# Four-layer network: spiking attention followed by three normalised convolutions

A Trainium2 kernel in Tile, and a series of changes to it. Each change is traced through the code, then its result is given.

Layers 0 and 1 leave their frames in DRAM, and `layers23` then walks 4 frames of 22 pairs (43 window tiles, 85 windows of 8 rows) in one software pipeline of 88 + 25 iterations. Iteration n issues `load` on `nc.sync` five pairs ahead, rescales and rounds the input on gpsimd, scalar and vector, and runs `layer2` for pair n, whose result goes into the ring `x3` of 26 pairs. Halo rows are copied between neighbouring windows of `x3` by DMAs on `nc.gpsimd`, and `layer3` reads a pair 25 iterations after `layer2` wrote it. `norm3` is a generator stepped twice per iteration; it turns the statistics in `st3` into the weights `band`, the edge value `zero` and the offset `const` of a frame. The framework derives semaphores and slot waits from the tile accesses, while `tc.issue_after` only adds queue order.

## The inputs

The reference program's inputs, by name, type and shape:

~~~text
x: float32 [4, 8, 512, 512]
L0_conv_Wq: float32 [512, 512]
L0_conv_bnq_g: float32 [512]
L0_conv_bnq_b: float32 [512]
L0_conv_bnq_m: float32 [512]
L0_conv_bnq_v: float32 [512]
L0_conv_Wk: float32 [512, 512]
L0_conv_bnk_g: float32 [512]
L0_conv_bnk_b: float32 [512]
L0_conv_bnk_m: float32 [512]
L0_conv_bnk_v: float32 [512]
L0_conv_Wv: float32 [512, 512]
L0_conv_bnv_g: float32 [512]
L0_conv_bnv_b: float32 [512]
L0_conv_bnv_m: float32 [512]
L0_conv_bnv_v: float32 [512]
L0_conv_Wp: float32 [512, 512]
L0_conv_bnp_g: float32 [512]
L0_conv_bnp_b: float32 [512]
L0_conv_bnp_m: float32 [512]
L0_conv_bnp_v: float32 [512]
L0_conv_bias_table: float32 [1023, 8]
L0_conv_gate_scale: float32 [512]
L0_conv_gate_shift: float32 [512]
L1_conv_w: float32 [8, 1, 13, 13]
L2_conv_weight: float32 [8, 8, 3, 3]
L2_conv_bias: float32 [8]
L3_conv_weight: float32 [8, 8, 3, 3]
L3_conv_bias: float32 [8]
~~~

## The kernel

This version passes the check below. Parts that the changes do not touch are left out, as marked.

~~~python
import math
from contextlib import ExitStack
import numpy as np
import concourse.bass as bass
import concourse.tile as tile
from concourse import bass_isa, mybir
from concourse._compat import with_exitstack
from concourse.masks import make_identity
F32 = mybir.dt.float32
BF16 = mybir.dt.bfloat16
F16 = mybir.dt.float16
F32R = mybir.dt.float32r
AF = mybir.ActivationFunctionType
ALU = mybir.AluOpType
AX = mybir.AxisListType
PSUM = bass.MemoryType.PSUM
P = 128
T, B, N, D, H = 4, 8, 512, 512, 8
DH = D // H
NC = N // P
G = 4
PAIR = B // G
EPS = 1e-5
MAX_Q = 127.0
ROUND = 12582912.0
K1, R1 = 13, 6
PH, NV = 4, D // 4
# ... lines 28 to 30 left out
SHIFTS = 4
# ... lines 32 to 34 left out
W_IN, W_STEP, W_ALL = 8, 6, 85
N_PAIRS = (W_ALL + 3) // 4
W2_N = 2 * N_PAIRS - 1
HALF = P // 2
LAG = 3
RING = 23 + LAG
def place(q):
    p, c = divmod(q, 4)
    return p, c // 2, (c % 2) ^ (c // 2)
def windows(k):
    p, j = divmod(k, 2)
    every = [(a, 4 * p + 2 * j + (a ^ j)) for a in range(2)]
    return [(a, q) for a, q in every if q < W_ALL]
def valid(q):
    return 0 if q == 0 else 1, W_IN if q == W_ALL - 1 else W_IN - 1
BN = [f"L0_conv_bn{n}_{s}" for n in "qkvp" for s in "gbmv"]
COLS = BN + ["L0_conv_gate_scale", "L0_conv_gate_shift"]
def shape_constants():
    p = np.arange(P)
    block = (p[:, None] // DH == p[None, :] // DH).astype(np.float32)
    mask2 = np.zeros((2, W_IN, B, W2_N, 2), np.float32)
    for k in range(W2_N):
        for a, q in windows(k):
            mask2[a, slice(*valid(q)), :, k] = 1
    group = p % B // PAIR
    ind = (group[:, None] == np.arange(G)).astype(np.float32)
    same = (group[:, None] == group[None, :]).astype(np.float32)
    slide = np.zeros((K1, PH, W1_IN + W1_OUT - 1, PH), np.float32)
    for d in range(K1):
# ... lines 64 to 76 left out
def network(ctx: ExitStack, tc: tile.TileContext, i: dict, out: bass.AP):
# ... lines 78 to 81 left out
    const = ctx.enter_context(tc.tile_pool(name="const", bufs=1))
    small = ctx.enter_context(tc.tile_pool(name="small", bufs=2))
    n_c = i["c128"].shape[1] - SHIFTS * M1
    c128 = const.tile([P, n_c], F32, name="c128")
    nc.gpsimd.dma_start(c128, i["c128"][:, :n_c])
    at = 0
    def part(n):
        nonlocal at
        at += n
        return c128[:, at - n : at]
    block, same, ind = part(P), part(P), part(G)
    mask2 = part(W2_N * 2)
    ident = const.tile([P, P], F32, name="ident")
    make_identity(nc, ident)
    n_half = PAIR * N * 2
    avg = const.tile([P, P], F32, name="avg")
    nc.vector.memset(avg, 1.0 / n_half)
    avg_quarter = const.tile([P, P], F32, name="avg_quarter")
    nc.vector.memset(avg_quarter, 0.5 / n_half)
    avg_same = const.tile([P, P], F32, name="avg_same")
    nc.vector.tensor_scalar_mul(avg_same, same, 1.0 / n_half)
    neg_half = const.tile([P, 4 * G], F32, name="neg_half")
    nc.vector.memset(neg_half, -0.5)
    def group_steps(stats, n_groups, n, mask, weights, psum, name, n_each=D // 2, bufs=2):
        mean, m2 = stats[:, :, :, 1], stats[:, :, :, 2]
        gs = [P, n_groups]
        buf = small.tile([P, n_groups, n], F32, tag="gbuf", name=f"gbuf_{name}")
        part_sum = small.tile(gs, F32, tag="gsum", name=f"gsum_{name}")
        m = small.tile(gs, F32, tag=f"gmean_{bufs}", name=f"gmean_{name}", bufs=bufs)
        r = small.tile(gs, F32, tag=f"grstd_{bufs}", name=f"grstd_{name}", bufs=bufs)
        masks = mask.unsqueeze(1).to_broadcast([P, n_groups, n]) if mask is not None else None
        def over_partitions(src):
            nc.vector.tensor_reduce(part_sum, src, AX.X, ALU.add)
            yield
            ps = psum.tile(gs, F32, tag="misc", name=f"gps_{name}")
            nc.tensor.matmul(ps, lhsT=weights, rhs=part_sum, start=True, stop=True)
            yield
            return ps
        if mask is None:
            nc.vector.tensor_copy(m, (yield from over_partitions(mean)))
        else:
            nc.vector.tensor_mul(buf, mean, masks)
            nc.vector.tensor_copy(m, (yield from over_partitions(buf)))
        nc.vector.tensor_sub(buf, mean, m.unsqueeze(2).to_broadcast([P, n_groups, n]))
        nc.vector.tensor_mul(buf, buf, buf)
        nc.vector.scalar_tensor_tensor(
            buf, m2, 1.0 / n_each, buf, op0=ALU.mult, op1=ALU.add
        )
        if mask is not None:
            nc.vector.tensor_mul(buf, buf, masks)
        nc.vector.tensor_scalar_add(r, (yield from over_partitions(buf)), EPS)
        nc.gpsimd.tensor_tensor(r, r, neg_half[:, :n_groups], op=ALU.pow)
        return m, r
    def group_stats(*args, **kwargs):
        steps = group_steps(*args, **kwargs)
        while True:
            try:
                next(steps)
            except StopIteration as end:
                return end.value
    r1 = const.tile([P, G, T], F32, name="r1")
    mr1 = const.tile([P, G, T], F32, name="mr1")
    st1 = [const.tile([P, T, PAIR, NC, 2, 6], F32, name=f"st1_{g}") for g in range(G)]
    band1d = tc.dram_tile([K1_P, B * SHIFTS * M1], F32, name="band1d")
    def norm1(g, psum):
        m, r = group_stats(
            st1[g].rearrange("p t b c k (h z) -> p t (b c k h) z", z=3), T, PAIR * NC * 4, None,
            avg_quarter, psum, f"x1_{g}", n_each=D // 4,
        )
        nc.vector.tensor_copy(r1[:, g, :], r)
        nc.vector.tensor_mul(mr1[:, g, :], m, r)
    with ExitStack() as s:
        layer0(s, tc, i, x_in, x1d, ident, block, avg, group_stats, st1, norm1, band1d)
    def pool(name, bufs=1, **where):
        return tc.tile_pool(name=name, bufs=bufs, reuse_waits="tile", **where)
    late = ctx.enter_context(pool("late", side="right"))
    st2 = late.tile([P, T, B, W1_N // 2 // N_PS1, 6], F32, name="st2")
    m2 = late.tile([P, T, G], F32, name="m2")
    r2 = late.tile([P, T, G], F32, name="r2")
    most = late.tile([P, G], F32, name="most")
    early = {
        "x": ctx.enter_context(pool("x2", 6, side="right")),
        "u": ctx.enter_context(pool("u2", 4, side="right")),
        "y": ctx.enter_context(pool("y2", 2, side="right")),
        "o": ctx.enter_context(pool("o3", 10, side="right")),
    }
    with ExitStack() as s:
        ps_1 = s.enter_context(pool("ps_2", space=PSUM))
        layer1 = Layer1(s, tc, i, x1d, x2d, avg, group_stats, r1, mr1, st2, m2, r2, most, band1d, ps_1, pool)
        layer1.group(0)
# ... lines 172 to 176 left out
        layer1.next_norm(G - 1)
    with ExitStack() as s:
        layers23(
            s, tc, x2d, out, ident, ind, mask2, avg_same, group_steps, m2, r2, most, w23, early, pool
        )
def layer0(s, tc, i, x_in, x1d, ident, block, avg, group_stats, st1, norm1, band1d):
    nc = tc.nc
    half_scale = 0.5 / math.sqrt(D)
    ps_mm = s.enter_context(tc.tile_pool(name="ps_mm", bufs=2, space=PSUM))
    ps_b = s.enter_context(tc.tile_pool(name="ps_b", bufs=2, space=PSUM))
    ps_1 = s.enter_context(tc.tile_pool(name="ps_1", bufs=1, space=PSUM))
    wpool = s.enter_context(tc.tile_pool(name="w0", bufs=1))
    wT = {n: wpool.tile([P, NC, D], F32, name=f"w_{n}") for n in "vkq"}
    c_twice = {n: wpool.tile([P, D], F32, name=f"c2_{n}") for n in "vkp"}
    toep = [wpool.tile([P, H, NC * P + N - P], BF16, name=f"toep_{j}") for j in range(3)]
    wpT = [wpool.tile([P, NC, D], F32R, name=f"wp_{j}") for j in range(2)]
    cols = wpool.tile([P, len(COLS), NC], F32, name="cols")
    a_half = wpool.tile([P, 4, NC], F32, name="a_half")
    c_half = wpool.tile([P, 4, NC], F32, name="c_half")
    xp = s.enter_context(tc.tile_pool(name="x0", bufs=10))
    small0 = s.enter_context(tc.tile_pool(name="s0", bufs=4))
    x1p = s.enter_context(tc.tile_pool(name="x1p", bufs=2))
    state = s.enter_context(tc.tile_pool(name="state", bufs=1))
    work = s.enter_context(tc.tile_pool(name="work", bufs=1))
    def load_weights(n):
        nc.scalar.dma_start(wT[n], i[f"wT_{n}"].rearrange("(c p) e -> p c e", p=P))
    nc.scalar.dma_start(cols.rearrange("p a b -> p (a b)"), i["cols"])
    bn = cols[:, :16, :].rearrange("p (n s) c -> p n s c", s=4)
    ones = wpool.tile([P, P], F32, name="ones")
    nc.vector.memset(ones, 1.0)
    def batch_norms():
        neg_half = wpool.tile([P, 4, NC], F32, name="nh0")
        nc.vector.memset(neg_half, -0.5)
        nc.vector.tensor_scalar_add(a_half, bn[:, :, 3, :], EPS)
        nc.gpsimd.tensor_tensor(a_half, a_half, neg_half, op=ALU.pow)
        nc.vector.tensor_mul(a_half, a_half, bn[:, :, 0, :])
        nc.vector.tensor_scalar_mul(a_half, a_half, 0.5)
        c = c_half[:, :3, :]
        nc.vector.scalar_tensor_tensor(
            c, bn[:, :3, 2, :], -1.0, a_half[:, :3, :], op0=ALU.mult, op1=ALU.mult
        )
        nc.vector.scalar_tensor_tensor(
            c, bn[:, :3, 1, :], 0.5, c, op0=ALU.mult, op1=ALU.add
        )
    def along_free(cols):
        ps = ps_mm.tile([P, D], F32, tag="mm", name="ps_free")
        for c in range(NC):
            diag = work.tile([P, P], F32, tag="diag", name="diag", bufs=2)
            nc.vector.tensor_scalar_mul(diag, ident, cols[:, c : c + 1])
            nc.tensor.matmul(
                ps[:, c * P : (c + 1) * P], lhsT=ones, rhs=diag, start=True, stop=True
            )
        return ps
    def phases(x):
        return x.rearrange("p (v g) -> p g v", g=PH)
    def prepare_in(n):
        j = "qkvp".index(n)
        scale = along_free(a_half[:, j, :])
        for k in range(NC):
            nc.vector.tensor_mul(wT[n][:, k, :], wT[n][:, k, :], scale)
        return nc.scalar.mul(c_twice[n], along_free(c_half[:, j, :]), 2.0).ins
    def prepare_bias():
        n_u = toep[0].shape[2]
        table = i["table"]
        hankel = state.tile([P, 2, n_u], F32, tag="h_o", name="hankel")
        rest = state.tile([P, 2, n_u], F32, tag="h_p", name="rest")
# ... lines 243 to 253 left out
    def load_out():
        wp32 = work.tile([P, NC, D], F32, tag="so", name="wp32")
        nc.scalar.dma_start(wp32, i["wT_p"].rearrange("(c p) e -> p c e", p=P))
        return wp32
    def prepare_out(wp32):
        gate_scale, gate_shift = cols[:, 16, :], cols[:, 17, :]
        shift = ps_1.tile([P, NC], F32, tag="misc", name="shift")
# ... lines 261 to 271 left out
        nc.vector.tensor_mul(c, c, a_half[:, 3, :])
        nc.vector.scalar_tensor_tensor(c, bn[:, 3, 1, :], 0.5, c, op0=ALU.mult, op1=ALU.add)
        nc.scalar.mul(
            c_twice["p"].rearrange("p (g v) -> p g v", g=PH), phases(along_free(c)), 2.0
        )
        scale = work.tile([P, D], F32, tag="v", name="scale_p", bufs=3)
        nc.scalar.copy(scale, along_free(a_half[:, 3, :]))
        for k in range(NC):
            wp = work.tile([P, D], F32, tag="v", name="wp_k", bufs=3)
# ... lines 281 to 287 left out
    def load_x(b, t, name):
        got = []
        for c in range(NC):
            xt = xp.tile([P, D], F32, tag="x", name=f"{name}_{b}_{t}_{c}")
            nc.sync.dma_start(xt, x_in[t, b, c * P : (c + 1) * P, :])
            got.append(xt)
        return got
    def count(xt, stats, pair):
        for c in range(NC):
            nc.vector.bn_stats(stats[:, pair, c, :], xt[c])
    def norm_of(g, t, stats):
        return group_stats(
            stats.rearrange("p b c (h z) -> p (b c h) z", z=3).unsqueeze(1), 1, PAIR * NC * 2,
            None, avg, ps_1, f"x0_{g}_{t}", bufs=2 * T + 1,
        )
    def new_stats(g, t):
        return small0.tile([P, PAIR, NC, 6], F32, tag="st0", name=f"st0_{g}_{t}")
    def fire(v, h, t, c_col, spikes):
        nc.vector.tensor_scalar(spikes, v, 1.0, None, op0=ALU.is_ge)
        if t < T - 1:
            nc.vector.scalar_tensor_tensor(v, v, 1.0, v, op0=ALU.is_lt, op1=ALU.mult)
            if c_col is None:
                nc.scalar.mul(h, v, 0.5)
            else:
                nc.scalar.activation(h, v, AF.Identity, bias=c_col, scale=0.5)
    def neuron_q(ps, c, t, spikes):
        a_col, c_col = a_half[:, 0, c : c + 1], c_half[:, 0, c : c + 1]
        h = h_of["q"][:, c, :]
        v = work.tile([P, N], F32, tag="v", name="v_q", bufs=3)
        if t == 0:
            nc.vector.tensor_scalar(v, ps, a_col, c_col, op0=ALU.mult, op1=ALU.add)
        else:
            nc.vector.scalar_tensor_tensor(v, ps, a_col, h, op0=ALU.mult, op1=ALU.add)
        fire(v, h, t, c_col, spikes)
    def potential(ps, n, c, t):
        before = c_twice[n] if t == 0 else h_of[n][:, c, :]
        v = work.tile([P, D], F32, tag="v", name=f"v_{n}", bufs=3)
        op = nc.vector.scalar_tensor_tensor(v, before, 0.5, ps, op0=ALU.mult, op1=ALU.add)
        potentials.append(op.ins)
        return v
    def keep(v, n, c, t):
        if t < T - 1:
            h = h_of[n][:, c, :]
            nc.vector.scalar_tensor_tensor(h, v, 1.0, v, op0=ALU.is_lt, op1=ALU.mult)
            nc.gpsimd.tensor_add(h, h, c_twice[n])
    def transposed(xt, k, m, r):
        ps = ps_1.tile([P, N], F32, tag="xT", name="ps_xT", bufs=2)
        for c in range(NC):
            nc.tensor.transpose(
                ps[:, c * P : (c + 1) * P], xt[c][:, k * P : (k + 1) * P], ident
            )
        xk = work.tile([P, N], F32, tag="xn", name="xn", bufs=6)
        nc.vector.tensor_scalar(xk, ps, m, r, op0=ALU.subtract, op1=ALU.mult)
        return xk
    def new_spikes():
        return {
            "q": work.tile([P, NC, N], F16, tag="q", name="q"),
            "k": work.tile([P, NC, D], BF16, tag="k", name="k"),
            "v": work.tile([P, NC, D], BF16, tag="vtok", name="vtok"),
        }
    def project_in(n, c, xn, got, t):
        ps = ps_mm.tile([P, D], F32, tag="mm", name="ps_in")
# ... lines 350 to 360 left out
    def attend(got, t):
        q, k, v = got["q"], got["k"], got["v"]
        kv = ps_1.tile([P, NC, P], F32, tag="misc", name="ps_kv")
# ... lines 364 to 370 left out
        kvb = work.tile([P, NC, P], F16, tag="kvb", name="kvb")
        nc.vector.tensor_mul(kvb, kv, block.unsqueeze(1).to_broadcast([P, NC, P]))
        spikes = work.tile([P, NC, N], F32R, tag="so", name="so")
        for j in range(NC):
            pa = ps_1.tile([P, N], F32, tag="pa", name="ps_a")
            pb = ps_b.tile([P, N], F32, tag="pb", name="ps_b")
# ... lines 377 to 394 left out
            w = work.tile([P, N], F32, tag="v", name="v_o", bufs=3)
# ... lines 396 to 404 left out
    def project_out(so, c, xt, b, t):
        dst = x1d[t][b]
        last = D + 2 * R1 - 1
        ps = ps_mm.tile([P, D], F32, tag="mm", name="ps_out")
# ... lines 409 to 415 left out
        x1 = x1p.tile([P, PH, X1_U], F32, tag="x1", name=f"x1s_{b}_{t}_{c}")
# ... lines 417 to 448 left out
    def statistics(g, t, pair, xt):
        key = g, t
        if pair == 0:
            norms[key] = new_stats(g, t)
        count(xt, norms[key], pair)
        if pair == PAIR - 1:
            norms[key] = norm_of(g, t, norms[key])
    def transpose(n, k):
        if n <= last:
            b, t = steps[n]
            xns.setdefault(n, []).append(transposed(xs[n], k, *norms[b // PAIR, t]))
            if k == NC - 1:
                del xs[n]
    def load(n):
        if n <= last:
            xs[n] = load_x(*steps[n], "x")
# ... lines 465 to 476 left out
    h_of = {n: state.tile([P, NC, N], F32, tag=f"h_{n}", name=f"h_{n}") for n in "vkq"}
    for n in range(-1, last + 1):
# ... lines 479 to 518 left out
        if n < 0:
# ... lines 520 to 524 left out
            for name in "op":
                h_of[name] = state.tile([P, NC, N], F32, tag=f"h_{name}", name=f"h_{name}")
def bands1(tc, i, band1d, psum, work, state):
    nc = tc.nc
    n_w, n_c = K1 + 2 * (PH - 1), i["c13"].shape[1]
    both = work.tile([K1, n_c + B * n_w], F32, tag="q", name="c13")
# ... lines 531 to 536 left out
    band = state.tile([K1_P, B, SHIFTS, M1], F32, tag="h_q", name="band1")
# ... lines 538 to 540 left out
    for r0 in range(0, W1_OUT, n_r):
        ps = psum.tile([K1_P, n_r, B, n_s], F32, tag="mm", name="ps_band")
# ... lines 543 to 559 left out
class Layer1:
    def __init__(
        self, s, tc, i, x1d, x2d, avg, group_stats, r1, mr1, st2, m2, r2, most, band1d, ps_1, pool
    ):
# ... lines 564 to 574 left out
        self.band = wpool.tile([K1_P, B, SHIFTS, M1], F32, name="band1")
        nc.sync.dma_start(self.band.rearrange("p c s m -> p (c s m)"), band1d)
        self.eye = wpool.tile([K1_P, SHIFTS, M1], F32, name="eye")
# ... lines 578 to 581 left out
        taps = wpool.tile([K1, B, K1], F32, name="taps")
        nc.sync.dma_start(taps, i["w1"].rearrange("k (c d) -> k c d", c=B))
        rows = wpool.tile([K1, B], F32, name="w1_rows")
        nc.vector.tensor_reduce(rows, taps, AX.X, ALU.add)
        ones = wpool.tile([K1, P], F32, name="ones")
        nc.vector.memset(ones, 1.0)
        ps = ps_1.tile([P, B], F32, tag="misc", name="ps_sum")
        nc.tensor.matmul(ps, lhsT=ones, rhs=rows, start=True, stop=True)
        self.w_sum = wpool.tile([P, B], F32, name="w_sum")
        nc.vector.tensor_copy(self.w_sum, ps)
    def image(self, g, b, t, off):
# ... lines 593 to 597 left out
        xt = self.xp.tile([K1_P, W1_N, X1_U], F32, tag="x", name=f"x1_{b}_{t}")
# ... lines 599 to 607 left out
        bt = self.bp.tile([K1_P, SHIFTS, M1], F32, tag="bt", name=f"bt_{b}_{t}")
# ... lines 609 to 612 left out
        xo = self.op.tile([P, n_half // N_PS1, N_PS1 * NV], F32, tag="xo", name=f"xo1_{b}_{t}")
        for a in range(n_half // N_PS1):
            ps = self.ps_c.tile([P, N_PS1 * NV], F32, tag="conv", name="ps_conv1")
            for z in range(SHIFTS):
                for q in range(2):
# ... lines 618 to 624 left out
                    )
            nc.scalar.activation(xo[:, a, :], ps, AF.Identity, bias=off[:, t : t + 1])
            at = b % PAIR
            nc.vector.bn_stats(self.st2[:, t, b, a, :], xo[:, a, :])
            nc.vector.tensor_reduce(hi[:, t, at, a : a + 1], xo[:, a, :], AX.X, ALU.max)
            nc.vector.tensor_reduce(lo[:, t, at, a : a + 1], xo[:, a, :], AX.X, ALU.min)
        dst = self.x2d[t]
        for q in range(2):
            for f in range(PH):
                engine = nc.gpsimd if f % 2 else nc.scalar
                engine.dma_start(
                    bass.AP(
# ... lines 637 to 641 left out
    def group(self, g):
        nc = self.nc
        n_a = W1_N // 2 // N_PS1
        self.ends[g] = [
            self.bp.tile([P, T, PAIR, n_a], F32, tag=name, name=f"{name}_{g}") for name in ("hi", "lo")
        ]
        for b in range(g * PAIR, (g + 1) * PAIR):
            off = self.bp.tile([P, T], F32, tag="off", name=f"off_{b}")
            nc.vector.tensor_scalar(
                off, self.mr1[:, g, :], self.w_sum[:, b : b + 1], -1.0, op0=ALU.mult, op1=ALU.mult
            )
            for t in range(T):
                self.image(g, b, t, off)
                if g > 0 and b % PAIR == 0 and t == 0:
                    self.next_norm(g - 1)
    def next_norm(self, g):
        nc = self.nc
        n_a = W1_N // 2 // N_PS1
        m, r = self.group_stats(
            self.st2[:, :, g * PAIR : (g + 1) * PAIR].rearrange(
                "p t b k (h z) -> p t (b k h) z", z=3
            ),
            T, PAIR * n_a * 2, None, self.avg, self.ps_1, f"x2_{g}",
        )
        nc.vector.tensor_copy(self.m2[:, :, g], m)
        nc.vector.tensor_copy(self.r2[:, :, g], r)
        every = [P, T, PAIR * n_a]
        hi, lo = (x.rearrange("p t b a -> p t (b a)") for x in self.ends.pop(g))
        nc.vector.tensor_sub(hi, hi, m.unsqueeze(2).to_broadcast(every))
        nc.vector.tensor_sub(lo, m.unsqueeze(2).to_broadcast(every), lo)
# ... lines 672 to 674 left out
def weights23(tc, i, pool, scratch, ps_1, ident):
    nc = tc.nc
    def col(name, n=1):
        return pool.tile([P, n], F32, name=name)
    n_taps = 3 * B
    w = {}
    c24 = pool.tile([n_taps, i["c24"].shape[1]], F32, name="c24")
    nc.scalar.dma_start(c24, i["c24"])
    w2 = pool.tile([n_taps, n_taps], F32, name="w2t")
    nc.scalar.dma_start(w2, i["w2"])
    w3 = pool.tile([n_taps, n_taps], F32, name="w3t")
# ... lines 686 to 691 left out
    def banded(taps, dtype, name, firsts):
        band = pool.tile([P, len(firsts), 3, HALF], dtype, name=name)
        for b, first in enumerate(firsts):
            ps = ps_1.tile([P, W_IN, n_taps], F32, tag="misc", name=f"ps_{name}")
            for row in range(W_IN):
                at = (W_IN - first - row) * B
                for a in range(2):
                    nc.tensor.matmul(
                        ps[a * HALF : (a + 1) * HALF, row, :], lhsT=c24[:, at : at + HALF],
                        rhs=taps, start=True, stop=True,
                    )
            for dx in range(3):
                nc.vector.tensor_copy(
                    band[:, b, dx, :].rearrange("p (r c) -> p r c", c=B),
                    ps[:, :, dx * B : (dx + 1) * B],
                )
        return band
    w["band3"] = band3 = banded(w3, F32, "band3", (-1, 1))
    w["sum3"] = pool.tile([P, 2, HALF], F32, name="sum3")
    nc.vector.tensor_add(w["sum3"], band3[:, :, 0, :], band3[:, :, 1, :])
    nc.vector.tensor_add(w["sum3"], w["sum3"], band3[:, :, 2, :])
    w["eye3"] = pool.tile([P, 2, 3, HALF], F32, name="eye3")
    nc.vector.memset(w["eye3"], 0.0)
    nc.vector.tensor_add(
        w["eye3"][:, 0, 1, B:], ident[:, : HALF - B], ident[:, HALF : P - B]
    )
    nc.vector.tensor_add(
        w["eye3"][:, 1, 1, : HALF - B], ident[:, B:HALF], ident[:, HALF + B :]
    )
    wall = scratch.tile([P, 2, D], F32, tag="y", name="wall")
# ... lines 722 to 727 left out
    nc.vector.tensor_scalar_mul(w2, w2, sw[:n_taps])
    nc.vector.tensor_scalar(w2, w2, MAX_Q, -MAX_Q, op0=ALU.min, op1=ALU.max)
    nc.vector.tensor_scalar(w2, w2, ROUND, ROUND, op0=ALU.add, op1=ALU.subtract)
    w["band2"] = banded(w2, BF16, "band2", (0,))
    w["xq"] = [pool.tile([P, 2, D + 4], BF16, name=f"xq_{j}") for j in range(3)]
    for xq in w["xq"]:
        nc.gpsimd.memset(xq, 0.0)
    w["st3"] = [pool.tile([P, W2_N, 6], F32, name=f"st3_{j}") for j in range(2)]
    for st3 in w["st3"]:
        nc.gpsimd.memset(st3, 0.0)
    w["sums"] = [pool.tile([P, 2, W2_N], F32, name=f"sums_{j}") for j in range(2)]
    w["inv"] = col("inv")
    w["m"], w["r"] = col("m_own", T), col("r_own", T)
    w["mr"] = col("mr_own", T)
# ... lines 742 to 744 left out
):
    nc = tc.nc
    ps_1 = s.enter_context(pool("ps_3", space=PSUM))
    ps_2 = s.enter_context(pool("ps_q", 3, space=PSUM))
    ps_3 = s.enter_context(pool("ps_r", 4, space=PSUM))
    wpool = s.enter_context(pool("w2", 2))
    one = wpool.tile([P, 1], F32, name="most_1")
    nc.vector.tensor_reduce(one, most, AX.X, ALU.max)
    ps = ps_1.tile([1, P], F32, tag="misc", name="ps_most")
    nc.tensor.transpose(ps, one, ident)
    top = wpool.tile([1, 1], F32, name="top")
# ... lines 756 to 758 left out
    ones = wpool.tile([1, P], F32, name="ones_1")
    nc.vector.memset(ones, 1.0)
    ps = ps_1.tile([P, 1], F32, tag="misc", name="ps_top")
    nc.tensor.matmul(ps, lhsT=ones, rhs=top, start=True, stop=True)
    sx = wpool.tile([P, 1], F32, name="sx")
    nc.vector.tensor_copy(sx, ps)
    nc.vector.tensor_mul(w["inv"], sx, w["sw"])
    nc.vector.reciprocal(w["inv"], w["inv"])
    for mine, src in ((w["m"], m2), (w["r"], r2)):
        own = wpool.tile([P, T, G], F32, tag="own", name="own")
        nc.vector.tensor_mul(own, src, ind.unsqueeze(1).to_broadcast([P, T, G]))
        nc.vector.tensor_reduce(mine, own, AX.X, ALU.add)
    nc.vector.tensor_scalar_mul(w["r"], w["r"], sx)
    nc.vector.scalar_tensor_tensor(
        w["mr"], w["m"], -1.0, w["r"], op0=ALU.mult, op1=ALU.mult
    )
    x3 = s.enter_context(pool("x3")).tile([P, 2 * RING, D + 2], F32, name="x3")
    def tiles(p):
        return [k for k in (2 * p, 2 * p + 1) if k < W2_N]
    def slot(t, p):
        return 2 * ((t * N_PAIRS + p) % RING)
    ahead, ready = {}, {}
    def load(t, p):
        ahead[t, p] = xt = early["x"].tile([P, 2, D], F32, tag="x", name=f"x2_{t}_{p}")
        src = x2d[t]
        first, second = (dict(windows(k)) for k in (2 * p, 2 * p + 1))
        for a, q in first.items():
            n = 2 if a in second else 1
            step = second[a] - q if n == 2 else 1
            nc.sync.dma_start(
                xt[a * HALF : (a + 1) * HALF, :n, :],
                bass.AP(
                    src.tensor, src.offset + q * W_STEP * B * D,
                    [[D, HALF], [step * W_STEP * B * D, n], [1, D]],
                ),
            )
    def normalise(t, p):
        n, n_p = len(tiles(p)), HALF * len(windows(tiles(p)[-1]))
        x = ahead.pop((t, p))[:n_p, :n, :]
        u = early["u"].tile([P, 2, D], F32, tag="u", name="u2")
        y = early["y"].tile([P, 2, D], F32, tag="y", name="y2")
        for j in range(n):
            nc.gpsimd.tensor_copy(
                u[:n_p, j, :].rearrange("p (v g) -> p v g", g=PH),
                x[:, j, :].rearrange("p (g v) -> p v g", g=PH),
            )
        op = nc.scalar.activation(
            y[:n_p, :n, :], u[:n_p, :n, :], AF.Identity, bias=w["mr"][:n_p, t : t + 1],
            scale=w["r"][:n_p, t : t + 1],
        )
        ready[t, p] = u, y[:n_p, :n, :]
        return op.ins
    def quantise(t, p):
        u, y = ready[t, p]
        n_p, n, _ = y.shape
        xq = w["xq"][(t * N_PAIRS + p) % 3]
        op = nc.vector.tensor_scalar(
            xq[:n_p, :n, 2 : D + 2], y, ROUND, ROUND, op0=ALU.add, op1=ALU.subtract
        )
        ready[t, p] = u, xq
        return op.ins
    def by_sums(t):
        return range(0 if t == 0 else 1, W2_N - 1, 1 if t == 0 else 2)
    def layer2(t, p):
        ks = tiles(p)
        n_p = HALF * len(windows(ks[-1]))
        u, xq = ready.pop((t, p))
        s0 = slot(t, p)
        st3 = w["st3"][t % 2]
        for j, k in enumerate(ks):
            ps = ps_2.tile([P, D], F32, tag="conv2", name="ps_conv2")
            for dx in range(3):
                for a, _ in windows(k):
                    half = slice(a * HALF, (a + 1) * HALF)
                    mm = nc.tensor.matmul(
                        ps[half, :], lhsT=w["band2"][half, 0, dx, :], rhs=xq[half, j, dx + 1 : dx + 1 + D],
                        start=dx == 0, stop=dx == 2,
                    )
            own = x3[:n_p, s0 + j, 1 : D + 1]
            sums = w["sums"][t % 2][:, :, k : k + 1]
            summed = k in by_sums(t)
            done["DVE"] = nc.vector.scalar_tensor_tensor(
                own, ps[:n_p, :], w["inv"][:n_p], u[:n_p, j, :], op0=ALU.mult, op1=ALU.add,
                accum_out=sums[:, 0, :] if summed else None,
            ).ins
            if summed:
                square = wpool.tile([P, D], BF16, tag="square", name="square")
                done["ACT"] = nc.scalar.activation(
                    square, own, AF.Square, bias=w["m"][:, t : t + 1], scale=-1.0,
                    accum_out=sums[:, 1, :],
                ).ins
            else:
                done["DVE"] = nc.vector.bn_stats(st3[:n_p, k, :], own).ins
        return mm.ins
    pairs = x3[:, :, 1 : D + 1].rearrange("p (n j) d -> p n j d", j=2)
    def halos(t, p0, p1):
        for c in range(4):
            first = max(p0, 1) if c == 0 else p0
            n = min(p1, (W_ALL - c + 3) // 4) - first
            _, j, a = place(c)
            before, j_b, a_b = place(c + 3)
            for q0, q1, n_q in split(t, first, n, before - 1):
                here = pairs[a * HALF : (a + 1) * HALF, q0 : q0 + n_q, j, :]
                there = pairs[a_b * HALF : (a_b + 1) * HALF, q1 : q1 + n_q, j_b, :]
                end = (W_IN - 1) * B
                yield here[:B], there[W_STEP * B : (W_STEP + 1) * B]
                yield there[end : end + B], here[B : 2 * B]
    def split(t, p, n, back):
        while n > 0:
            q0, q1 = slot(t, p) // 2, slot(t, p + back) // 2
            now = min(n, RING - q0, RING - q1)
            yield q0, q1, now
            n, p = n - now, p + now
    def norm3(t):
        st3 = w["st3"][t % 2]
        ks = by_sums(t)
        ks = slice(ks.start, ks.stop, ks.step)
        total, squares = (w["sums"][t % 2][:, j, ks] for j in range(2))
        nc.vector.tensor_scalar_mul(total, total, 1.0 / D)
        for h in range(2):
            nc.vector.tensor_copy(st3[:, ks, 3 * h + 1], total)
        nc.vector.tensor_scalar(total, total, w["m"][:, t : t + 1], None, op0=ALU.subtract)
        nc.vector.tensor_mul(total, total, total)
        nc.vector.scalar_tensor_tensor(
            total, total, -1.0 * D, squares, op0=ALU.mult, op1=ALU.add
        )
        for h in range(2):
            nc.vector.tensor_scalar_mul(st3[:, ks, 3 * h + 2], total, 0.5)
        st3 = st3.rearrange("p k (h z) -> p (k h) z", z=3)
        nc.vector.tensor_scalar_add(st3[:, :, 1], st3[:, :, 1], w["b2"])
        m, r = yield from group_steps(
            st3.unsqueeze(1), 1, W2_N * 2, mask2, avg_same, ps_1, f"x3_{t}"
        )
        zero = wpool.tile([P, 1], F32, tag="zero", name="zero")
        nc.vector.tensor_sub(zero, m, w["b2"])
        band = wpool.tile([P, 2, 3, HALF], F32, tag="band", name="band_t")
        nc.vector.scalar_tensor_tensor(
            band, w["band3"], r, w["eye3"], op0=ALU.mult, op1=ALU.add
        )
        scaled = wpool.tile([P, 1], F32, tag="scaled", name="scaled")
        nc.vector.tensor_mul(scaled, zero, r)
        yield
        ps = ps_1.tile([P, 1], F32, tag="misc", name="ps_const")
        for a in range(2):
            half = slice(a * HALF, (a + 1) * HALF)
            nc.tensor.matmul(
                ps[half, :], lhsT=w["sum3"][half, a, :], rhs=scaled[half, :], start=True, stop=True
            )
        const = wpool.tile([P, 1], F32, tag="const", name="const")
        nc.vector.tensor_sub(const, w["b23"], ps)
        norms[t] = zero, band, const
        yield
    def layer3(t, p, zero, band, const):
        ks = tiles(p)
        s0 = slot(t, p)
        n_p = HALF * len(windows(ks[-1]))
        edge = x3[:n_p, s0 : s0 + len(ks), 0 : D + 2 : D + 1]
        nc.gpsimd.tensor_copy(edge, zero[:n_p].unsqueeze(2).to_broadcast([n_p, len(ks), 2]))
        ps = [ps_3.tile([P, D], F32, tag="conv3", name="ps_conv3") for _ in ks]
        for dx in range(3):
            for j, k in enumerate(ks):
                for a, q in windows(k):
                    half = slice(a * HALF, (a + 1) * HALF)
                    b = 1 if q == W_ALL - 1 else a ^ j
                    nc.tensor.matmul(
                        ps[j][b * HALF : (b + 1) * HALF, :], lhsT=band[half, b, dx, :],
                        rhs=x3[half, s0 + j, dx : dx + D],
                        start=dx == 0, stop=dx == 2,
                    )
        for j, k in enumerate(ks):
            q = 4 * p + 2 * j
            used = slice(HALF if q == W_ALL - 1 else 0, P)
            o = early["o"].tile([P, D], F32, tag="o", name="o3")
            nc.scalar.activation(o[used], ps[j][used], AF.Identity, bias=const[used])
            row, n = q * W_STEP + 1, 2 * W_STEP
            at = 2 * B
            if q == 0:
                row, n, at = row - 1, n + 1, at - B
            if q == W_ALL - 1:
                n, at = W_STEP + 1, HALF
            nc.sync.dma_start(
                out[t, :, row : row + n, :].rearrange("c r w -> r c w"), o[at : at + n * B, :]
            )
    n_chunk = N_PAIRS // 2
    copies, at_once = [], 0
    n_all = T * N_PAIRS
    norms, norm, done = {}, iter(()), {}
    for n in range(n_all + N_PAIRS + LAG):
        if n < n_all:
            for m in range(6) if n == 0 else [n + 5]:
                if m < n_all:
                    load(*divmod(m, N_PAIRS))
            with ExitStack() as order:
                for op in done.values():
                    order.enter_context(tc.issue_after(op))
                for m in range(3) if n == 0 else [n + 2]:
                    if m < n_all:
                        first = normalise(*divmod(m, N_PAIRS))
                for m in range(2) if n == 0 else [n + 1]:
                    if m < n_all:
                        then = quantise(*divmod(m, N_PAIRS))
            with tc.issue_after(first), tc.issue_after(then):
                did = layer2(*divmod(n, N_PAIRS))
        next(norm, None)
        if n_chunk < n <= n_all + 3 and n % n_chunk == 3:
            t, p = divmod(n - 3 - n_chunk, N_PAIRS)
            copies = list(halos(t, p, p + n_chunk))
            at_once = -(-len(copies) // (n_chunk - 2))
        for _ in range(min(at_once, len(copies))):
            nc.gpsimd.dma_start(*copies.pop(0))
        if n >= N_PAIRS + LAG:
            t, p = divmod(n - N_PAIRS - LAG, N_PAIRS)
            with tc.issue_after(did):
                layer3(t, p, *norms[t])
        if n < n_all and n % N_PAIRS == N_PAIRS - 1:
            norm = norm3(n // N_PAIRS)
        next(norm, None)
def kernel(**inputs):
    import concourse.bacc as bacc
    from concourse.bass_utils import run_bass_kernel_spmd
    a = {k: np.asarray(v) for k, v in inputs.items()}
    c128, c13, c24 = shape_constants()
    taps = (2, 1, 3, 0)
    arrays = {
        "x": a["x"],
        **{f"wT_{n}": a[f"L0_conv_W{n}"].T for n in "qkvp"},
        "cols": np.stack([a[n] for n in COLS]).reshape(len(COLS), NC, P).transpose(2, 0, 1).reshape(P, -1),
        "table": a["L0_conv_bias_table"].T,
        "w1": a["L1_conv_w"][:, 0].transpose(1, 0, 2).reshape(K1, B * K1),
        "w2": a["L2_conv_weight"].transpose(taps).reshape(3 * B, 3 * B),
        "w3": a["L3_conv_weight"].transpose(taps).reshape(3 * B, 3 * B),
        "b2": np.tile(a["L2_conv_bias"], W2_ROWS)[:, None],
        "b3": np.tile(a["L3_conv_bias"], W2_ROWS)[:, None],
# ... lines 992 to 997 left out
    aps = {
        k: nc.dram_tensor(f"in_{k}", v.shape, F32, kind="ExternalInput").ap()
        for k, v in arrays.items()
    }
    out = nc.dram_tensor("out_0", (T, B, N, D), F32, kind="ExternalOutput").ap()
    with tile.TileContext(nc) as tc:
        network(tc, aps, out)
    got = run_bass_kernel_spmd(nc, [{f"in_{k}": v for k, v in arrays.items()}], core_ids=[0])
    return got.results[0]["out_0"]
~~~

## The check

Each version is built for the chip and then run in the instruction-level simulator with its race detector on. The run must end, and the outputs must be finite and agree with the reference within bounds. A version can fail by a data race (a PSUM bank conflict among them), a semaphore race, a deadlock, NaN or inf, wrong values, a read of memory that it has not written, or a refusal by the build. The simulator fills memory that was never written with NaN and refuses most reads of bytes that still belong to an earlier tile. Tile gives a tile its slot at its first write; tiles of one tag take their slots in the order in which the code first writes them, while other ready work may be reordered; a deadlock over slots is found when the kernel is built.

## Change 1, to the kernel above

~~~diff
--- before.py
+++ after.py
@@ -163,7 +163,7 @@
         "x": ctx.enter_context(pool("x2", 6, side="right")),
         "u": ctx.enter_context(pool("u2", 4, side="right")),
         "y": ctx.enter_context(pool("y2", 2, side="right")),
-        "o": ctx.enter_context(pool("o3", 10, side="right")),
+        "o": ctx.enter_context(pool("o3", 6, side="right")),
     }
     with ExitStack() as s:
         ps_1 = s.enter_context(pool("ps_2", space=PSUM))
~~~

The pool that holds the output tiles of `layer3` goes from ten buffers to six, with nothing else altered. Two things are to be checked: whether each `o3` tile's slot is rewritten only after the `nc.sync.dma_start` to `out` that reads it has finished, and whether `layer3`'s activations and stores can always get one of the six slots without a circular wait with the loads on `nc.sync`.

`layer3` makes one `o3` tile per entry of `tiles(p)`: two per pair and one for pair 21, so 43 per frame. Each has one writer, `nc.scalar.activation(o[used], ...)`, and one reader, the `nc.sync.dma_start` to `out`. With six slots, tile i takes the slot of tile i-6, and that slot's release depends on every accessor of the old tile, its store included. The Trainium skill, "DMA: Bandwidth & Descriptors", states that the full count of 16 means all data has landed. For window 84 only partitions 64 to 127 are written, and the store reads 64 to 119, so no leftover bytes go out.

For its data the store of tile i-6 needs only its own activation, coded earlier. On the same queue, the load of pair n+5 waits for the `x` slot of pair n-1, read by the gpsimd copies of `normalise` in iteration n-3; their `u` slot was last read by `layer2` of pair n-5. A `conv3` tile waits for the activation four tiles back. Every wait points at earlier code, so no circle can close.

Verdict: it passes the check.

Result: the version passed the check.

## Change 2, to the kernel above

~~~diff
--- before.py
+++ after.py
@@ -735,7 +735,6 @@
     w["st3"] = [pool.tile([P, W2_N, 6], F32, name=f"st3_{j}") for j in range(2)]
     for st3 in w["st3"]:
         nc.gpsimd.memset(st3, 0.0)
-    w["sums"] = [pool.tile([P, 2, W2_N], F32, name=f"sums_{j}") for j in range(2)]
     w["inv"] = col("inv")
     w["m"], w["r"] = col("m_own", T), col("r_own", T)
     w["mr"] = col("mr_own", T)
@@ -792,7 +791,7 @@
                     [[D, HALF], [step * W_STEP * B * D, n], [1, D]],
                 ),
             )
-    def normalise(t, p):
+    def quantise(t, p):
         n, n_p = len(tiles(p)), HALF * len(windows(tiles(p)[-1]))
         x = ahead.pop((t, p))[:n_p, :n, :]
         u = early["u"].tile([P, 2, D], F32, tag="u", name="u2")
@@ -802,23 +801,15 @@
                 u[:n_p, j, :].rearrange("p (v g) -> p v g", g=PH),
                 x[:, j, :].rearrange("p (g v) -> p v g", g=PH),
             )
-        op = nc.scalar.activation(
+        nc.scalar.activation(
             y[:n_p, :n, :], u[:n_p, :n, :], AF.Identity, bias=w["mr"][:n_p, t : t + 1],
             scale=w["r"][:n_p, t : t + 1],
         )
-        ready[t, p] = u, y[:n_p, :n, :]
-        return op.ins
-    def quantise(t, p):
-        u, y = ready[t, p]
-        n_p, n, _ = y.shape
         xq = w["xq"][(t * N_PAIRS + p) % 3]
-        op = nc.vector.tensor_scalar(
-            xq[:n_p, :n, 2 : D + 2], y, ROUND, ROUND, op0=ALU.add, op1=ALU.subtract
+        nc.vector.tensor_scalar(
+            xq[:n_p, :n, 2 : D + 2], y[:n_p, :n, :], ROUND, ROUND, op0=ALU.add, op1=ALU.subtract
         )
         ready[t, p] = u, xq
-        return op.ins
-    def by_sums(t):
-        return range(0 if t == 0 else 1, W2_N - 1, 1 if t == 0 else 2)
     def layer2(t, p):
         ks = tiles(p)
         n_p = HALF * len(windows(ks[-1]))
@@ -835,20 +826,10 @@
                         start=dx == 0, stop=dx == 2,
                     )
             own = x3[:n_p, s0 + j, 1 : D + 1]
-            sums = w["sums"][t % 2][:, :, k : k + 1]
-            summed = k in by_sums(t)
-            done["DVE"] = nc.vector.scalar_tensor_tensor(
-                own, ps[:n_p, :], w["inv"][:n_p], u[:n_p, j, :], op0=ALU.mult, op1=ALU.add,
-                accum_out=sums[:, 0, :] if summed else None,
-            ).ins
-            if summed:
-                square = wpool.tile([P, D], BF16, tag="square", name="square")
-                done["ACT"] = nc.scalar.activation(
-                    square, own, AF.Square, bias=w["m"][:, t : t + 1], scale=-1.0,
-                    accum_out=sums[:, 1, :],
-                ).ins
-            else:
-                done["DVE"] = nc.vector.bn_stats(st3[:n_p, k, :], own).ins
+            nc.vector.scalar_tensor_tensor(
+                own, ps[:n_p, :], w["inv"][:n_p], u[:n_p, j, :], op0=ALU.mult, op1=ALU.add
+            )
+            nc.vector.bn_stats(st3[:n_p, k, :], own)
         return mm.ins
     pairs = x3[:, :, 1 : D + 1].rearrange("p (n j) d -> p n j d", j=2)
     def halos(t, p0, p1):
@@ -861,8 +842,8 @@
                 here = pairs[a * HALF : (a + 1) * HALF, q0 : q0 + n_q, j, :]
                 there = pairs[a_b * HALF : (a_b + 1) * HALF, q1 : q1 + n_q, j_b, :]
                 end = (W_IN - 1) * B
-                yield here[:B], there[W_STEP * B : (W_STEP + 1) * B]
-                yield there[end : end + B], here[B : 2 * B]
+                nc.gpsimd.dma_start(here[:B], there[W_STEP * B : (W_STEP + 1) * B])
+                nc.gpsimd.dma_start(there[end : end + B], here[B : 2 * B])
     def split(t, p, n, back):
         while n > 0:
             q0, q1 = slot(t, p) // 2, slot(t, p + back) // 2
@@ -870,21 +851,7 @@
             yield q0, q1, now
             n, p = n - now, p + now
     def norm3(t):
-        st3 = w["st3"][t % 2]
-        ks = by_sums(t)
-        ks = slice(ks.start, ks.stop, ks.step)
-        total, squares = (w["sums"][t % 2][:, j, ks] for j in range(2))
-        nc.vector.tensor_scalar_mul(total, total, 1.0 / D)
-        for h in range(2):
-            nc.vector.tensor_copy(st3[:, ks, 3 * h + 1], total)
-        nc.vector.tensor_scalar(total, total, w["m"][:, t : t + 1], None, op0=ALU.subtract)
-        nc.vector.tensor_mul(total, total, total)
-        nc.vector.scalar_tensor_tensor(
-            total, total, -1.0 * D, squares, op0=ALU.mult, op1=ALU.add
-        )
-        for h in range(2):
-            nc.vector.tensor_scalar_mul(st3[:, ks, 3 * h + 2], total, 0.5)
-        st3 = st3.rearrange("p k (h z) -> p (k h) z", z=3)
+        st3 = w["st3"][t % 2].rearrange("p k (h z) -> p (k h) z", z=3)
         nc.vector.tensor_scalar_add(st3[:, :, 1], st3[:, :, 1], w["b2"])
         m, r = yield from group_steps(
             st3.unsqueeze(1), 1, W2_N * 2, mask2, avg_same, ps_1, f"x3_{t}"
@@ -939,33 +906,22 @@
             nc.sync.dma_start(
                 out[t, :, row : row + n, :].rearrange("c r w -> r c w"), o[at : at + n * B, :]
             )
-    n_chunk = N_PAIRS // 2
-    copies, at_once = [], 0
+    chunks = [0, 11, 19, N_PAIRS]
     n_all = T * N_PAIRS
-    norms, norm, done = {}, iter(()), {}
+    norms, norm = {}, iter(())
     for n in range(n_all + N_PAIRS + LAG):
         if n < n_all:
             for m in range(6) if n == 0 else [n + 5]:
                 if m < n_all:
                     load(*divmod(m, N_PAIRS))
-            with ExitStack() as order:
-                for op in done.values():
-                    order.enter_context(tc.issue_after(op))
-                for m in range(3) if n == 0 else [n + 2]:
-                    if m < n_all:
-                        first = normalise(*divmod(m, N_PAIRS))
-                for m in range(2) if n == 0 else [n + 1]:
-                    if m < n_all:
-                        then = quantise(*divmod(m, N_PAIRS))
-            with tc.issue_after(first), tc.issue_after(then):
-                did = layer2(*divmod(n, N_PAIRS))
+            for m in range(2) if n == 0 else [n + 1]:
+                if m < n_all:
+                    quantise(*divmod(m, N_PAIRS))
+            did = layer2(*divmod(n, N_PAIRS))
         next(norm, None)
-        if n_chunk < n <= n_all + 3 and n % n_chunk == 3:
-            t, p = divmod(n - 3 - n_chunk, N_PAIRS)
-            copies = list(halos(t, p, p + n_chunk))
-            at_once = -(-len(copies) // (n_chunk - 2))
-        for _ in range(min(at_once, len(copies))):
-            nc.gpsimd.dma_start(*copies.pop(0))
+        t, p = divmod(n - 1, N_PAIRS)
+        if 0 <= t < T and p + 1 in chunks:
+            halos(t, chunks[chunks.index(p + 1) - 1], p + 1)
         if n >= N_PAIRS + LAG:
             t, p = divmod(n - N_PAIRS - LAG, N_PAIRS)
             with tc.issue_after(did):
~~~

Statistics now come from `bn_stats` for every window, `normalise` merges into `quantise`, halo copies are issued at once per chunk, and several ordering hints go. Two things are to be checked: whether each `halos` call touches only `x3` slots already written and finishes its frame before `layer3` reads them, and whether `st3` holds frame `t`'s statistics in every column `norm3` reads.

With `chunks = [0, 11, 19, N_PAIRS]` and `divmod(n - 1, N_PAIRS)`, frame t calls `halos` at n = 22t+11, 22t+19 and 22t+22, for pairs 0-10, 11-18 and 19-21. At n = 0 the divmod gives t = -1, which `0 <= t` rejects. A call touches pairs p0-1 to p1-1 (from pair 0 when p0 is 0), and `layer2` has already written every pair up to p1-1. The copies read rows 1 and 6 of a window and write rows 0 and 7, so they do not feed one another. The last call stands three iterations before `layer3(t, 0)` at 22t+25. By then `layer2` has reused ring places only of pairs before frame t, since the ring holds 26.

`nc.vector.bn_stats(st3[:n_p, k, :], own)` now runs for all 43 values of k, the last in iteration 22t+21, before that iteration's closing `next(norm, None)`. The upper half of column 42 keeps its memset plus multiples of `w["b2"]`, and `mask2` is 0 there. Frame t+2 rewrites the same `st3` from iteration 22t+44, after `norm3(t)` has last read it in 22t+22.

Verdict: it passes the check.

Result: the version passed the check.

## Change 3, on top of change 2

~~~diff
--- before.py
+++ after.py
@@ -163,7 +163,7 @@
         "x": ctx.enter_context(pool("x2", 6, side="right")),
         "u": ctx.enter_context(pool("u2", 4, side="right")),
         "y": ctx.enter_context(pool("y2", 2, side="right")),
-        "o": ctx.enter_context(pool("o3", 10, side="right")),
+        "o": ctx.enter_context(pool("o3", 6, side="right")),
     }
     with ExitStack() as s:
         ps_1 = s.enter_context(pool("ps_2", space=PSUM))
@@ -920,7 +920,7 @@
             did = layer2(*divmod(n, N_PAIRS))
         next(norm, None)
         t, p = divmod(n - 1, N_PAIRS)
-        if 0 <= t < T and p + 1 in chunks:
+        if t < T and p + 1 in chunks:
             halos(t, chunks[chunks.index(p + 1) - 1], p + 1)
         if n >= N_PAIRS + LAG:
             t, p = divmod(n - N_PAIRS - LAG, N_PAIRS)
~~~

The pool for `o3` tiles goes from ten buffers to six, and the condition guarding the `halos` call loses its lower bound on `t`. Two things are to be checked: whether every `halos` call, including any at `n` equal to 0, copies only `x3` slots that `layer2` has written, and whether six `o3` slots let `layer3` proceed with each store finished before its slot is reused.

At n = 0 the loop runs `layer2(0, 0)`, which writes ring pair 0 of `x3`, and then `divmod(n - 1, N_PAIRS)` gives t = -1, p = 21. `t < T` holds and 22 is in `chunks`, so `halos(-1, 19, 22)` is called. For c = 0, `place(3)` gives a `back` of -1, and `split` computes q0 = (-22 + 19) % 26 = 23 and q1 = (-22 + 18) % 26 = 22 with three pairs. The first copy reads `there[W_STEP * B : (W_STEP + 1) * B]` from ring pairs 22 to 24 of `x3`. `layer2` first writes those at n = 22 to 24, so their bytes still carry what earlier tiles left there.

On a chip this would do no harm: the copies land in pairs 22 to 25, which `layer2` rewrites in full before any later copy or matmul reads them.

For `o3`, tile i takes the slot of tile i-6 once that tile's store has finished. For its data the store needs only its own earlier activation, so six slots hold. The simulator refuses the first halo copy's read of `x3`, long before any `o3` tile exists.

Verdict: it reads memory that it has not written, or goes out of bounds.

Result: the version read memory that it had not written, or went out of bounds.

~~~text
RuntimeError: Attempt to read data for sbuf tensor x3_17443 (id: 1758) accessed memory that's potentially conflicting with
  - x_7_3_2_14065 (line 291, id: 1512)
  - xr_7_2_1_14495 (line 291, id: 1545)
  - xr_7_2_2_14497 (line 291, id: 1546)
  - xr_7_2_3_14499 (line 291, 
~~~

## Change 4, on top of change 2

~~~diff
--- before.py
+++ after.py
@@ -163,7 +163,7 @@
         "x": ctx.enter_context(pool("x2", 6, side="right")),
         "u": ctx.enter_context(pool("u2", 4, side="right")),
         "y": ctx.enter_context(pool("y2", 2, side="right")),
-        "o": ctx.enter_context(pool("o3", 10, side="right")),
+        "o": ctx.enter_context(pool("o3", 6, side="right")),
     }
     with ExitStack() as s:
         ps_1 = s.enter_context(pool("ps_2", space=PSUM))
@@ -801,7 +801,7 @@
                 u[:n_p, j, :].rearrange("p (v g) -> p v g", g=PH),
                 x[:, j, :].rearrange("p (g v) -> p v g", g=PH),
             )
-        nc.scalar.activation(
+        op = nc.scalar.activation(
             y[:n_p, :n, :], u[:n_p, :n, :], AF.Identity, bias=w["mr"][:n_p, t : t + 1],
             scale=w["r"][:n_p, t : t + 1],
         )
~~~

The pool for `o3` tiles goes from ten buffers to six, and `quantise` binds the result of its activation to the name `op`. Two things are to be checked: whether an `o3` slot is always released by its store to `out` before `layer3` writes it again, without a circular wait, and whether the binding of `op` leaves the emitted instructions and their order as they were.

An `o3` tile is written by `nc.scalar.activation(o[used], ps[j][used], ...)` and read by one `nc.sync.dma_start` to `out`. Pairs 0 to 20 of a frame make two tiles and pair 21 makes one. With six slots, the activation of tile i waits for the release of tile i-6, which depends on both accessors of that tile, and so on the store's completion and not just its issue. For its data that store waits only for its own activation, coded earlier. `nc.sync` also carries the loads: in iteration n, `load` of pair n+5 needs the `x` slot of pair n-1, read by the gpsimd copies of `quantise` in iteration n-2. A `conv3` tile needs the activation four tiles back. All these waits reach back in the code, so none can close a circle with a later store.

`op = nc.scalar.activation(` passes the same operands, bias and scale at the same point. `op` is local to `quantise`, which neither reads nor returns it and ends with `ready[t, p] = u, xq`. No `tc.issue_after` receives it, so the activation keeps its place and its dependencies.

Verdict: it passes the check.

Result: the version passed the check.

## Change 5, to the kernel above

~~~diff
--- before.py
+++ after.py
@@ -835,20 +835,10 @@
                         start=dx == 0, stop=dx == 2,
                     )
             own = x3[:n_p, s0 + j, 1 : D + 1]
-            sums = w["sums"][t % 2][:, :, k : k + 1]
-            summed = k in by_sums(t)
-            done["DVE"] = nc.vector.scalar_tensor_tensor(
-                own, ps[:n_p, :], w["inv"][:n_p], u[:n_p, j, :], op0=ALU.mult, op1=ALU.add,
-                accum_out=sums[:, 0, :] if summed else None,
-            ).ins
-            if summed:
-                square = wpool.tile([P, D], BF16, tag="square", name="square")
-                done["ACT"] = nc.scalar.activation(
-                    square, own, AF.Square, bias=w["m"][:, t : t + 1], scale=-1.0,
-                    accum_out=sums[:, 1, :],
-                ).ins
-            else:
-                done["DVE"] = nc.vector.bn_stats(st3[:n_p, k, :], own).ins
+            nc.vector.scalar_tensor_tensor(
+                own, ps[:n_p, :], w["inv"][:n_p], u[:n_p, j, :], op0=ALU.mult, op1=ALU.add
+            )
+            nc.vector.bn_stats(st3[:n_p, k, :], own)
         return mm.ins
     pairs = x3[:, :, 1 : D + 1].rearrange("p (n j) d -> p n j d", j=2)
     def halos(t, p0, p1):
~~~

In `layer2`, every window now gets its statistics from `bn_stats`, and the `accum_out` sums, the `square` activation and the entries in `done` are removed. Two things are to be checked: whether everything `norm3` reads from `w["sums"]` has been written for frame `t`, and whether `normalise`, `quantise` and `layer2` stay correctly ordered when `done` holds no instructions.

`w["sums"]` is made right after the loop that memsets `w["st3"]`, and the line that follows it is `w["inv"] = col("inv")`. Its columns were filled in `layer2` by two arguments, `accum_out=sums[:, 0, :] if summed else None` and `accum_out=sums[:, 1, :]`, and the diff deletes both. `norm3` is unchanged. For t = 0, `by_sums` is `range(0, 42, 1)`, so `total` is row 0, columns 0 to 41, of `sums_0`. The first instruction on it, `nc.vector.tensor_scalar_mul(total, total, 1.0 / D)`, reads those 42 columns before anything has been put into them.

With `done` left as `{}`, `for op in done.values()` enters no context, and only queue-order hints are lost. `normalise` and `quantise` still return `first` and `then`, and `layer2` still returns `mm.ins`. The dependencies through `u`, `y`, `xq` and `x3` come from the tile accesses, so the order of these three holds.

The break is therefore at the end of iteration 21, in the first step of `norm3(0)`. On a chip the leftover bytes would also replace the means that `bn_stats` had put into `st3`.

Verdict: it reads memory that it has not written, or goes out of bounds.

Result: the version read memory that it had not written, or went out of bounds.

~~~text
RuntimeError: Attempt to read data for sbuf tensor sums_0_15700 (id: 1648) accessed memory that's uninitialized
~~~
